# A change to a kernel

A Trainium2 kernel in raw Bass. Each change is traced through the code before it is run; then its result is given, and at the end why.

## The inputs

From the reference program:

~~~python
kernel_name = 'mk_macaron_d1_jaxref_r8_473f1d'
~~~

The reference program's inputs, by name, type and shape:

~~~text
L0_attn_x: float32 [8, 512, 128]
L0_attn_Wq: float32 [128, 1024]
L0_attn_Wk: float32 [128, 1024]
L0_attn_Wv: float32 [128, 1024]
L0_attn_Wb: float32 [128, 8]
L0_attn_Wa: float32 [128, 8]
L0_attn_Wo: float32 [1024, 128]
L0_attn_ln1_w: float32 [128]
L0_attn_ln1_b: float32 [128]
L0_attn_ln2_w: float32 [128]
L0_attn_ln2_b: float32 [128]
L0_attn_W1: float32 [128, 512]
L0_attn_b1: float32 [512]
L0_attn_W2: float32 [512, 128]
L0_attn_b2: float32 [128]
L0_ffn_w1_w: float32 [512, 128]
L0_ffn_w1_s: float32 [512]
L0_ffn_w2_w: float32 [512, 128]
L0_ffn_w2_s: float32 [512]
L0_ffn_h1_w: float32 [512, 512]
L0_ffn_h1_s: float32 [512]
L0_ffn_h2_w: float32 [512, 512]
L0_ffn_h2_s: float32 [512]
L0_ffn_w3_w: float32 [128, 512]
L0_ffn_w3_s: float32 [128]
~~~

## The kernel

This version passes the check below. Parts that the changes do not touch are left out, as marked.

~~~python
from contextlib import ExitStack
import concourse.bass as bass
from concourse import mybir
B, T, D, H, HID = 8, 512, 128, 8, 512
C = 128
NC = T // C
U = NC * H
KB = HID // 128
BS = 32
NBLK = C // BS
EPS_LN, EPS_L2 = 1e-5, 1e-6
NEG = -1e30
# ... lines 13 to 25 stand in the diff
    return (b, c) == (B - 1, NC - 1)
def build_program(nc, d):
    f32, f32r, bf16, i32 = mybir.dt.float32, mybir.dt.float32r, mybir.dt.bfloat16, mybir.dt.int32
    ALU, ACT, AX = mybir.AluOpType, mybir.ActivationFunctionType, mybir.AxisListType
    ctx = ExitStack()
    with ctx:
        def sb(name, shape, dt=f32):
            return ctx.enter_context(nc.sbuf_tensor(name, shape, dt))
        def sem(name):
            return ctx.enter_context(nc.semaphore(name))
# ... lines 36 to 75 left out
        V = sb("V", [128, U, 128])
        KD = sb("KD", [128, U - H, 128])
        KT = sb("KT", [128, U, 128])
        QET = sb("QET", [128, U, 128])
        R = sb("R", [128, U, 128])
        MT = sb("MT", [128, U, 128])
        TB = sb("TB", [128, U, 64])
        state = sb("state", [128, H, 128])
        gated1 = TB[:, :, :].rearrange("p (k a) b -> p k (a b)", k=KB)
# ... lines 85 to 114 left out
        bank = [ctx.enter_context(nc.psum_tensor(f"bank{i}", [128, 512], f32)) for i in range(8)]
        def heads(bk):
            return bk[:, :].rearrange("p (h n) -> p h n", h=4)
# ... lines 118 to 123 left out
        def layer_bank(n, b, part):
            return (0, 2, 0, 2)[part] if (n, b) == ("f1", 1) else (4, 0, 4, 2)[part]
# ... lines 126 to 161 left out
        F = {"f1": ffn_sems("f1"), "f2": ffn_sems("f2")}
# ... lines 163 to 186 left out
        b_out, b_in = sem("b_out"), sem("b_in")
        b_init, b_prod, b_R = sem("b_init"), sem("b_prod"), sem("b_R")
        b_Tout, b_Rout = sem("b_Tout"), sem("b_Rout")
        b_TB, b_Rin = sem("b_TB"), sem("b_Rin")
        j_full, j_dve, j_act = sem("j_full"), sem("j_dve"), sem("j_act")
        s_ks, s_rhs = sem("s_ks"), sem("s_rhs")
        s_w, s_wc = sem("s_w"), sem("s_wc")
        s_up, s_S = sem("s_up"), sem("s_S")
        s_o, s_oc = sem("s_o"), sem("s_oc")
# ... lines 196 to 221 stand in the diff
            def rows_of(x, b):
                return x[bass.ds(b, 1), :, :].rearrange("o (c p) n -> p (o c) n", p=128)
            def load_xin(b):
                if not isinstance(b, int) or b > 0:
                    sp.wait_ge(F["f1"]["tr"], b)
                sp.dma_start(xin[:, :, :], rows_of(d["x"], b)).then_inc(ld_x, 16)
            def load_x1(b):
                if not isinstance(b, int) or b > 0:
                    sp.wait_ge(x1_moved, b)
                sp.dma_start(x1[:, :, :], rows_of(d["x"], b)).then_inc(ld_x1, 16)
            load_xin(0)
            for dst, src in ((cols[:, :], d["cols"]), (w1[:, :], d["w1T"]), (w2[:, :], d["w2T"])):
                sp.dma_start(dst, src).then_inc(ld_w, 16)
            for dst, src in ((h1[:, :, :], d["h1T"].rearrange("(k p) n -> p k n", p=128)),
# ... lines 236 to 239 left out
                sp.dma_start(dst, src).then_inc(ld_h, 16)
            load_x1(0)
            for dst, src in ((wba[:, 0:H], d["Wb"]), (wba[:, H:], d["Wa"]),
# ... lines 243 to 246 left out
                sp.dma_start(dst, src).then_inc(ld_a, 16)
# ... lines 248 to 254 left out
            def blocks(b, c):
                sp.wait_ge(p_dk, b * 2 * NC + 2 * c + 2)
                for p in range(NBLK):
                    r = slice(BS * p, BS * p + BS)
                    sp.dma_start(blocks_out[p, H * c:H * c + H, :, :].rearrange("u j i -> j u i"),
                                 R[r, H * c:H * c + H, r]).then_inc(b_out, 16)
# ... lines 261 to 268 left out
            def k_store(b, c):
                sp.wait_ge(k_turned, (b - 1) * NC + c + 1)
                sp.dma_start(k_rows[c, :, :], R[:, H * c:H * c + H, :].rearrange("p h n -> p (h n)")).then_inc(k_out, 16)
# ... lines 272 to 293 left out
            def e_load(b, c):
                if c == 1:
                    sp.wait_ge(e_out, 16 * b)
                    sp.wait_ge(F["f1"]["hid"], KB * min(b + 2, B))
# ... lines 298 to 326 left out
            def back(b):
# ... lines 328 to 334 left out
                for p, col in ((0, 0), (2, 0), (1, BS)):
                    sp.dma_start(TB[BS * p:BS * p + BS, :, col:col + BS],
                                 t_back[p, :, :, :].rearrange("u i c -> i u c")).then_inc(b_TB, 16)
                sp.wait_ge(b_Rout, b * 16 + 16)
                for p in range(NBLK):
                    r = slice(BS * p, BS * p + BS)
                    sp.dma_start(R[r, :, r], r_back[p, :, :, :].rearrange("u c i -> c u i")).then_inc(b_Rin, 16)
# ... lines 342 to 353 left out
            for t in range(1, B - 2):
                P(t), load_x1(t + 1), load_xin(t + 2), back(t), scaled_rows(t), rows(t + 1), store(t - 1), grow_in(t + 1, 0)
            P(B - 2), load_x1(B - 1), back(B - 2), scaled_rows(B - 2), rows(B - 1), store(B - 3), grow_in(B - 1, 0)
            P(B - 1), back(B - 1), scaled_rows(B - 1), store(B - 2), store(B - 1)
            sp.wait_ge(st_out, B * 16)
        @block.gpsimd
        def _(pool):
# ... lines 361 to 376 left out
            def scaled_k0(c):
                u = slice(H * c, H * c + H)
# ... lines 379 to 381 left out
                pool.tensor_tensor(KD[:, u, :], krow[c], kds[:, u].unsqueeze(2).to_broadcast([128, H, 128]), ALU.mult
# ... lines 383 to 388 left out
            def norm(b, g):
                heads_of = slice(H if g == NC else 0, H if g == 0 else 2 * H)
# ... lines 391 to 394 left out
            def mask(s, b, c):
                u = slice(H * c, H * c + H)
# ... lines 397 to 400 left out
            def scaled_k(s, b, c):
                u = slice(H * c, H * c + H)
# ... lines 403 to 406 left out
                pool.tensor_tensor(KD[:, u, :], krow[c],
                                   kds[:, u].unsqueeze(2).to_broadcast([128, H, 128]), ALU.mult).then_inc(p_kd, 1)
            def scaled_q(b, c):
                u = slice(H * c, H * c + H)
                pool.wait_ge(e_in, 16 * ((b - 1) * (NC - 1) + c))
                pool.wait_ge(p_kq, b * 2 * NC + 2 * c + 2)
                pool.tensor_tensor(QET[:, u, :], QET[:, u, :], erow.rearrange("p (h n) -> p h n", h=H), ALU.mult
# ... lines 414 to 416 left out
            def invert(b):
# ... lines 418 to 420 left out
                for j in range(BS - 1):
# ... lines 422 to 425 left out
                    pool.tensor_tensor(prod, A3[:, j, j + 1:].unsqueeze(2).to_broadcast([128, n, m]),
                                       T3[:, j:j + 1, 0:m].to_broadcast([128, n, m]), ALU.mult).then_inc(b_prod, 1)
# ... lines 428 to 430 left out
                pool.tensor_tensor(A3, T3.rearrange("q i c -> q c i"),
                                   ones[:, :].unsqueeze(2).to_broadcast([128, BS, BS]), ALU.mult).then_inc(b_R, 1)
# ... lines 433 to 459 left out
            for t in range(1, B - 1):
                SP(t - 1, t)
            SP(B - 2, B - 1), SP(B - 1, None)
        @block.vector
        def _(dve):
            def rsqrt(done, b, x, y, ta, tb):
# ... lines 466 to 468 left out
                dve.tensor_scalar(y.bitcast(i32), ta.bitcast(i32), -1, 0x5F3759DF, ALU.mult, ALU.add).then_inc(done, 1)
                for i in range(3):
                    dve.wait_ge(done, n + 3 * i + 2)
                    dve.tensor_tensor(ta, y, y, ALU.mult).then_inc(done, 1)
                    dve.wait_ge(done, n + 3 * i + 3)
                    dve.scalar_tensor_tensor(out=tb, in0=ta, scalar=-0.5, in1=x, op0=ALU.mult, op1=ALU.mult
                                             ).then_inc(done, 1)
                    dve.wait_ge(done, n + 3 * i + 4)
                    dve.scalar_tensor_tensor(out=y, in0=tb, scalar=1.5, in1=y, op0=ALU.add, op1=ALU.mult
                                             ).then_inc(done, 1)
            def moments(s, b, x, eps=EPS_LN):
# ... lines 480 to 487 left out
                dve.tensor_scalar(s.mean[:, :], s.mean[:, :], 0.5, None, ALU.mult)
                dve.tensor_scalar(s.ve[:, :], s.tb[:, :], 1.0 / D, eps, ALU.mult, ALU.add)
                dve.scalar_tensor_tensor(out=s.ta[:, :], in0=s.ta[:, :], scalar=0.25, in1=s.ta[:, :],
                                         op0=ALU.mult, op1=ALU.mult).then_inc(s.sq, 1)
                dve.wait_ge(s.sq, b + 1)
                dve.tensor_tensor(s.ve[:, :], s.ve[:, :], s.ta[:, :], ALU.add).then_inc(s.var, 1)
            def normed(s, b, x, out):
                dve.wait_ge(s.newton, b * RSQRT_STEPS + RSQRT_STEPS)
                for c in range(NC):
                    last = dve.tensor_scalar(out[:, c, :], x[:, c, :], s.mean[:, c:c + 1], s.rs[:, c:c + 1],
                                             ALU.subtract, ALU.mult)
# ... lines 499 to 504 left out
            def LN_F1(b):
                dve.wait_ge(ld_x, b * 16 + 16)
                layernorm(ln_f["f1"], b, xin, xin)
# ... lines 508 to 518 left out
            def gating(n, b, o):
# ... lines 520 to 522 left out
                dve.scalar_tensor_tensor(out=gated(n, b)[:, o, :], in0=bank[gate_bank(n, b, o) + 1][:, :], scalar=s2[:, o:o + 1],
                                         in1=gate_out(n, b, o), op0=ALU.mult, op1=ALU.mult).then_inc(f["hid"], 1)
            def result(n, b, x):
                f = F[n]
                dve.wait_ge(f["l4"], b + 1)
                dve.tensor_tensor(xn[:, :, :], heads(bank[4]), s3row[:, :].unsqueeze(1).to_broadcast([128, NC, D]),
                                  ALU.mult).then_inc(f["sc"], 1)
# ... lines 530 to 536 left out
            def N_rows(b, out, first, done):
                s = ln_n
                dve.wait_ge(s.newton, b * RSQRT_STEPS + RSQRT_STEPS)
                for c in range(NC):
                    last = dve.tensor_scalar(out[:, c, :], x1[:, c, :], s.mean[:, c:c + 1], s.rs2[:, first + c:first + c + 1],
                                             ALU.subtract, ALU.mult)
# ... lines 543 to 547 left out
            def N_moments(b):
# ... lines 549 to 553 left out
                dve.tensor_scalar(s.v2[:, NC:], s.ve[:, :], 1.0 + EPS_LN, EPS_LN * EPS_LN, ALU.mult, ALU.add).then_inc(n_v2, 1)
            def gates_abs(b):
                dve.wait_ge(n_logit, b + 1)
                z = logit_bank(b)[:, 0:NC * 2 * H]
                dve.tensor_scalar(lz[:, :], z, -1.0, None, ALU.mult).then_inc(n_abs, 1)
                dve.wait_ge(n_abs, b * 2 + 1)
                dve.tensor_tensor(absz[:, :], z, lz[:, :], ALU.max).then_inc(n_abs, 1)
            def gates_log(b):
                dve.wait_ge(n_ln, b + 1)
                z4 = logit_bank(b)[:, 0:NC * 2 * H].rearrange("p (c s h) -> p c s h", c=NC, s=2)
                l4 = lz[:, :].rearrange("p (c s h) -> p c s h", c=NC, s=2)
                for s, dst in ((0, lgb), (1, lga)):
                    last = dve.scalar_tensor_tensor(out=dst[:, :].rearrange("p (c h) -> p c h", c=NC), in0=z4[:, :, s, :],
                                                    scalar=0.0, in1=l4[:, :, s, :], op0=ALU.min, op1=ALU.subtract)
                last.then_inc(n_lg, 1)
            def cumulated(b):
                dve.wait_ge(n_g, b + 1)
                if b > 0:
                    dve.wait_ge(g_out, b * 16)
                dve.tensor_copy(gT[:, :], logit_bank(b)[0:U, 4 * U:4 * U + C]).then_inc(n_gT, 1)
                dve.tensor_copy(gn[:, :], logit_bank(b)[:, 2 * U:4 * U]).then_inc(n_gn, 1)
                dve.wait_ge(n_lg, b + 1)
                dve.tensor_tensor(biasj[:, :], lgb[:, :], logit_bank(b)[:, 2 * U:3 * U], ALU.subtract).then_inc(n_bias, 1)
                dve.wait_ge(n_bias, b + 1)
                dve.tensor_tensor(kdl[:, :], biasj[:, :], gn[:, U:2 * U], ALU.add).then_inc(p_kdl, 1)
            def carry(b):
                dve.wait_ge(p_gexp, b + 1)
                dve.tensor_scalar(egn[:, :], eg_n[:, :], -1.0, None, ALU.mult)
# ... lines 582 to 588 left out
            def squares(b, g):
# ... lines 590 to 596 left out
                dve.tensor_tensor(bsq[:, lo:hi, :], bst[:, lo:hi, 1::3], bst[:, lo:hi, 1::3], ALU.mult).then_inc(p_ss1, 1)
                dve.wait_ge(p_ss1, k + 1)
                dve.scalar_tensor_tensor(out=bss[:, lo:hi, :], in0=bsq[:, lo:hi, :], scalar=64.0, in1=bst[:, lo:hi, 2::3],
                                         op0=ALU.mult, op1=ALU.add).then_inc(p_ss2, 1)
# ... lines 601 to 603 left out
            def unit_k(b, c):
                dve.wait_ge(p_norm, (b - 1) * NG + c + 1)
                dve.tensor_tensor(krow[c], krow[c], rnorm[:, 0:H].unsqueeze(2).to_broadcast([128, H, 128]), ALU.mult
# ... lines 607 to 611 left out
                dve.transpose(R[:, H * c:H * c + H, :].rearrange("p h n -> p (h n)"), krow[c].rearrange("p h n -> p (h n)")
                              ).then_inc(k_turned, 1)
            def unit_q(b, c):
                u = slice(H * c, H * c + H)
                n = (b - 1) * NC + c
                dve.wait_ge(p_norm, (b - 1) * NG + c + 2)
                dve.tensor_tensor(QET[:, u, :], QET[:, u, :], rnorm[:, H:].unsqueeze(2).to_broadcast([128, H, 128]), ALU.mult
# ... lines 619 to 630 left out
            def norms0(x):
                done = (a_sq, a_sk)[x]
                dve.wait_ge(done, 1)
                dve.tensor_tensor(bsq0, bst0[:, :, 1::3], bst0[:, :, 1::3], ALU.mult).then_inc(done, 1)
                dve.wait_ge(done, 2)
                dve.scalar_tensor_tensor(out=bsq0, in0=bsq0, scalar=64.0, in1=bst0[:, :, 2::3],
                                         op0=ALU.mult, op1=ALU.add).then_inc(done, 1)
# ... lines 638 to 643 left out
            def unit_k0(c):
                dve.wait_ge(a_knorm, RSQRT_STEPS)
                dve.tensor_tensor(krow[c], krow[c], rnorm0[:, 1, c, :].unsqueeze(2).to_broadcast([128, H, 128]), ALU.mult
                                  ).then_inc(p_unit, 1)
            def mask0(c):
                u = slice(H * c, H * c + H)
# ... lines 650 to 653 left out
            def decayed_k0(c):
                dve.wait_ge(d_exp, c + 1)
                for g in range(2):
                    u = slice(H * c + 4 * g, H * c + 4 * g + 4)
                    dve.wait_ge(p_kk, 2 * c + g + 1)
                    dve.tensor_tensor(R[:, u, :], heads(bank[(4, 6)[g]]), MT[:, u, :], ALU.mult).then_inc(p_dk, 1)
            def decayed_q0(c):
                for g in range(2):
                    u = slice(H * c + 4 * g, H * c + 4 * g + 4)
                    dve.wait_ge(p_kq, 2 * c + g + 1)
                    dve.tensor_tensor(MT[:, u, :], heads(bank[(5, 2)[g]]), MT[:, u, :], ALU.mult).then_inc(p_dq, 1)
            def scaled_q0(c):
                u = slice(H * c, H * c + H)
                dve.wait_ge(d_eg, c)
                dve.wait_ge(p_trc, 2 * NC + 2 * c + 2)
                dve.tensor_tensor(QET[:, u, :], qT, QET[:, u, :], ALU.mult).then_inc(p_qe, 1)
            def P_alone():
# ... lines 671 to 683 left out
                dve.memset(TB[0:BS, :, BS:2 * BS], 0.0).then_inc(a_TB, 1)
                F1_result(1), decayed_q0(0), N_moments(1), decayed_q0(1), scaled_q0(1), N_newton(1), N_rows(1, xn1, NC, ln_n.rows)
                decayed_q0(2), scaled_q0(2), N_rows(1, n0, 0, n_n0), decayed_q0(3), scaled_q0(3)
            def decayed_k(b, c, g):
                u = slice(H * c + 4 * g, H * c + 4 * g + 4)
                dve.wait_ge(d_exp, b * NC + c + 1)
                dve.wait_ge(p_kk, b * 2 * NC + 2 * c + g + 1)
                dve.tensor_tensor(R[:, u, :], heads(bank[6 + g]), MT[:, u, :], ALU.mult).then_inc(p_dk, 1)
            def decayed_q(b, c, g):
                u = slice(H * c + 4 * g, H * c + 4 * g + 4)
                dve.wait_ge(p_kq, b * 2 * NC + 2 * c + g + 1)
                dve.tensor_tensor(MT[:, u, :], heads(bank[6 + g]), MT[:, u, :], ALU.mult).then_inc(p_dq, 1)
            def M_result(b):
                dve.wait_ge(m_xab2, b + 1)
                if b > 0:
                    dve.wait_ge(st_out, b * 16)
                dve.wait_ge(m_down, b + 1)
                dve.tensor_tensor(x2[:, :, :], heads(bank[6]), x1m[:, :, :], ALU.add).then_inc(m_x2, 1)
            def move(b):
                if b > 0:
                    dve.wait_ge(m_x2, b)
# ... lines 705 to 714 stand in the diff
                    u = H * c + 4 * g + h
                    last = dve.scalar_tensor_tensor(out=V[:, u, :], in0=heads(bank[g])[:, h, :], scalar=egn[:, u:u + 1],
                                                    in1=V[:, u, :], op0=ALU.mult, op1=ALU.add)
                last.then_inc(s_rhs, 1)
            def new_state(b, c, g):
                dve.wait_ge(s_up, b * 6 + 2 * c + g + 1)
                if c == 0:
                    dve.tensor_copy(state[:, 4 * g:4 * g + 4, :], heads(bank[g])).then_inc(s_S, 1)
                    return
                for h in range(4):
                    hh = 4 * g + h
                    last = dve.scalar_tensor_tensor(out=state[:, hh, :], in0=state[:, hh, :],
                                                    scalar=egC[:, H * c + hh:H * c + hh + 1],
                                                    in1=heads(bank[g])[:, h, :], op0=ALU.mult, op1=ALU.add)
                last.then_inc(s_S, 1)
            def attended(b, c):
                dve.wait_ge(s_y, b * NC + c + 1)
                if c == 0:
                    dve.wait_ge(x1_moved, b + 1)
                dve.tensor_tensor(xa[:, c, :], bank[2][:, 0:D], xa[:, c, :], ALU.add).then_inc(s_xa, 1)
# ... lines 735 to 741 stand in the diff
                if p == 1:
# ... lines 743 to 749 stand in the diff
                    squares(p, c)
                if c < NC - 1:
                    new_state(s, c, 0), new_state(s, c, 1)
                if p is not None:
                    decayed_k(p, c - 1, 0), unit_k(p, c), decayed_k(p, c - 1, 1)
                    if c < NC - 1:
                        unit_q(p, c - 1)
                attended(s, c)
            def SP(s, p, f1):
# ... lines 759 to 782 left out
            LN_F1(0)
            dve.wait_ge(ld_w, 3 * 16)
            for o in range(KB):
                gating("f1", 0, o)
            dve.wait_ge(ld_h, 5 * 16)
            dve.tensor_scalar(s3row[:, :], s3row[:, :], 0.5, None, ALU.mult).then_inc(F["f2"]["sc"], 1)
            dve.wait_ge(F["f2"]["sc"], 1)
            unit_blocks(0), LN_F1(1)
            F1_result(0), N_moments(0), N_newton(0), N_rows(0, xn1, NC, ln_n.rows), gating("f1", 1, 0), N_rows(0, n0, 0, n_n0)
# ... lines 792 to 812 stand in the diff
            for o in range(KB):
# ... lines 814 to 820 stand in the diff
            for o in range(KB):
                gating("f2", B - 1, o)
            result("f2", B - 1, x2)
        @block.scalar
        def _(act):
            def input_T(n, b):
                act.wait_ge(F[n]["tr"], b + 1)
                act.activation(xT[:, :], bank[0][:, :], ACT.Copy).then_inc(F[n]["xT"], 1)
            def silus_F(n, b, blocks=ALL):
# ... lines 830 to 832 left out
                for o in blocks:
# ... lines 834 to 836 left out
                    act.activation(gate_out(n, b, o), bank[gate_bank(n, b, o)][:, :], ACT.Silu, scale=s1[:, o:o + 1]
                                   ).then_inc(f["silu"], 1)
            def gelus2(n, b, pair):
                for i in range(2):
                    o = 2 * pair + i
                    act.wait_ge(F[n]["l2"], b * KB + o + 1)
                    act.activation(other[n][:, o, :], bank[layer_bank(n, b, pair) + i][:, :], ACT.Gelu, scale=sh1[:, o:o + 1]
                                   ).then_inc(F[n]["g2"], 1)
            def gelus3(n, b, pair):
                for i in range(2):
                    o = 2 * pair + i
# ... lines 848 to 857 stand in the diff
            def N_logs(b):
                act.wait_ge(n_abs, b * 2 + 2)
                act.activation(ez[:, :], absz[:, :], ACT.Exp, scale=-1.0).then_inc(n_exp, 1)
                act.wait_ge(n_exp, b + 1)
                act.activation(lz[:, :], ez[:, :], ACT.Ln, bias=1.0).then_inc(n_ln, 1)
            def exps(b):
                act.wait_ge(n_gn, b + 1)
                if b > 0:
                    act.wait_ge(p_carry, b)
# ... lines 867 to 873 left out
            def F2_late(b):
                for s in range(FFN_SLOTS):
# ... lines 876 to 879 left out
                    if s in LATE_SLOTS:
                        joined(b + 1, LATE_SLOTS.index(s))
            def F2(b, with_join, with_n):
                for s in range(FFN_SLOTS):
# ... lines 884 to 887 left out
                    if with_join and s in JOIN_SLOTS:
                        joined(b + 1, JOIN_SLOTS.index(s))
# ... lines 890 to 903 left out
            def silu(b, c, i):
# ... lines 905 to 908 left out
                u = slice(H * c + 4 * (i % 2), H * c + 4 * (i % 2) + 4)
                dst = (QET[:, u, :], krow[c][:, 4 * (i % 2):4 * (i % 2) + 4, :], V[:, u, :])[i // 2]
                act.activation(dst, heads(bank[4 + n % 2]), ACT.Silu).then_inc(p_silu, 1)
            def copy_T(b, c, g):
                u = slice(H * c + 4 * g, H * c + 4 * g + 4)
                act.wait_ge(p_tr, 4 * NC + g + 1)
                act.activation(KT[:, u, :], heads(bank[6 + g]), ACT.Copy).then_inc(p_trc, 1)
            def solved(b, c, g):
                u = slice(H * c + 4 * g, H * c + 4 * g + 4)
                act.wait_ge(s_w, b * 8 + 2 * c + g + 1)
                act.activation(V[:, u, :], heads(bank[g]), ACT.Copy).then_inc(s_wc, 1)
            def output_T(b, c, g):
                act.wait_ge(s_o, b * 8 + 2 * c + g + 1)
                act.activation(oT[:, 4 * g:4 * g + 4, :], heads(bank[2 + g]), ACT.Copy).then_inc(s_oc, 1)
            def M_input(b):
                act.wait_ge(m_tr, b + 1)
                act.activation(xT[:, :], bank[0][:, :], ACT.Identity, scale=ln2w, bias=ln2b).then_inc(m_xT, 1)
# ... lines 926 to 929 left out
            def silus0(c, x):
                for g in range(2):
                    n = place(0, c, 2 * x + g)
                    act.wait_ge(p_proj, n + 1)
                    dst = krow[c][:, 4 * g:4 * g + 4, :] if x == 1 else V[:, H * c + 4 * g:H * c + 4 * g + 4, :]
                    act.activation(dst, heads(bank[lone_bank(n)]), ACT.Silu).then_inc(p_silu, 1)
            def copies0(x, c):
                for g in range(2):
# ... lines 938 to 940 left out
                    dst = KT[:, H * c + 4 * g:H * c + 4 * g + 4, :] if x else qT[:, 4 * g:4 * g + 4, :]
                    act.activation(dst, heads(bank[lone_turn(x, g)]), ACT.Copy).then_inc(p_trc, 1)
            def unit_q0(c):
                act.wait_ge(a_qnorm, RSQRT_STEPS)
                for h in range(H):
                    u = H * c + h
                    last = act.activation(V[:, u, :], V[:, u, :], ACT.Copy, scale=rnorm0[:, 0, c, h:h + 1])
                last.then_inc(a_unit, 1)
            def growth0(c):
                u = slice(H * c, H * c + H)
                act.wait_ge(a_rows[c], 16)
                act.activation(QET[:, u, :], QET[:, u, :], ACT.Exp).then_inc(d_eg, 1)
            def P_alone():
                silus_F("f1", 1, (3,))
                for c in range(NC):
                    silus0(c, 1)
                exps(0), decays(0, 0), copies0(1, 0), decays(0, 1), copies0(1, 1), decays(0, 2), copies0(1, 2), copies0(1, 3)
                decays(0, 3)
                act.wait_ge(p_kd, NC - 1)
                gelus2("f1", 1, 0), gelus2("f1", 1, 1)
                for c in range(NC):
                    silus0(c, 0)
                for c in range(1, NC):
                    growth0(c)
# ... lines 965 to 981 stand in the diff
                        exps(1)
            def SP_step(s, p, c, f1):
                if p is not None:
                    silu(p, c, 2), silu(p, c, 3)
                solved(s, c, 0), solved(s, c, 1)
                if p is not None:
                    decays(p, c - 1), silu(p, c, 0), silu(p, c, 1)
                output_T(s, c, 0), output_T(s, c, 1)
                if p is not None:
# ... lines 991 to 1016 left out
            for t in range(1, B - 1):
                SP(t - 1, t, t + 1), F1(t + 1), F2(t - 1, True, True)
            SP(B - 2, B - 1, None)
            input_T("f2", B - 2)
            act.wait_ge(q_out, 16 * NC * (B - 1))
            silus_F("f2", B - 2), F2_late(B - 2)
            SP(B - 1, None, None)
            input_T("f2", B - 1), silus_F("f2", B - 1), F2(B - 1, False, False)
        @block.tensor
        def _(pe):
            def transposes(rows, done, bk=0):
                for c in range(NC):
                    last = pe.transpose(bank[bk][:, 128 * c:128 * c + 128], rows[:, c, :], ident[:, :])
                last.then_inc(done, 1)
            def half_layer(w, src, k, pair, bk, done):
                for i in range(2):
                    o = 2 * pair + i
                    last = pe.matmul(bank[bk + i][:, :], w[:, k, 128 * o:128 * o + 128], src[:, k, :],
# ... lines 1035 to 1037 left out
            def down(w, src, k, done):
                for c in range(NC):
                    last = pe.matmul(bank[4][:, 128 * c:128 * c + 128], src[:, k, 128 * c:128 * c + 128], w[:, k, :],
# ... lines 1041 to 1046 left out
            def layer1(n, b, o):
# ... lines 1048 to 1055 left out
                bk = gate_bank(n, b, o)
                for w, bk in ((w1, bk), (w2, bk + 1)):
                    pe.matmul(bank[bk][:, :], w[:, 128 * o:128 * o + 128], xT[:, :], start=True, stop=True
                              ).then_inc(f["gate"], 1)
            def slot(n, b, s):
                f, part, k = F[n], s // KB, s % KB
                if part == 0:
                    pe.wait_ge(f["hid"], b * KB + (KB if (n, b) == ("f1", 1) else k + 1))
                if part == 2:
                    pe.wait_ge(f["g2"], b * KB + (2 if k == 0 else k + 1))
                if part < 2:
                    half_layer(h1, gated(n, b), k, part, layer_bank(n, b, part), f["l2"])
                elif part < 4:
                    half_layer(h2, other[n], k, part - 2, layer_bank(n, b, part), f["l3"])
# ... lines 1070 to 1084 left out
                    slot("f1", b, s)
                    if s >= FFN_SLOTS - 2 * NC:
                        keys_queries(b - 1, (s - FFN_SLOTS + 2 * NC) // 2, s % 2)
            def F2(b, started, join_slots, with_n):
                for o in range(2 if started else 0, KB):
                    layer1("f2", b, o)
                for s in range(FFN_SLOTS):
                    if s == 0 and started:
                        pe.wait_ge(F["f1"]["sc"], b + 3)
                    if s in join_slots:
# ... lines 1095 to 1101 stand in the diff
                        N_T(b + 2)
                    if with_n and s == 13:
                        N_logits(b + 2)
                    if with_n and s == 17:
                        N_sums(b + 2)
            def N_T(b):
                pe.wait_ge(ln_n.rows, b + 1)
                transposes(xn1, n_tr, turn_bank(b))
            def N_logits(b):
                pe.wait_ge(n_nT, b + 1)
# ... lines 1112 to 1128 left out
                    pe.wait_ge(p_unit, b * NC + c + 1)
                pe.wait_ge(p_dk, b * 2 * NC + 2 * c - 1 + g)
                for h in range(4):
                    last = pe.transpose(bank[6 + g][:, 128 * h:128 * h + 128], krow[c][:, 4 * g + h, :], ident[:, :])
                last.then_inc(p_tr, 1)
            def keys_keys(b, c, g):
                if at_end(b, c):
                    pe.wait_ge(p_trc, 4 * NC + g + 1)
                elif g == 0:
                    pe.wait_ge(k_in[c % 2], 16 * NBLK * (2 * (b - 1) + c // 2 + 1))
# ... lines 1139 to 1145 stand in the diff
                last.then_inc(p_kk, 1)
            def keys_queries(b, c, g):
                if c == NC - 1 and g == 0:
                    pe.wait_ge(q_in[1], 16 * NBLK * b)
                if c == 0 and g == 0:
                    pe.wait_ge(q_in[0], 16 * NBLK * (NC - 1) * b)
                    pe.wait_ge(m_x2, b)
                    pe.wait_ge(p_dk, b * 2 * NC + 2 * NC)
                if c > 0:
                    pe.wait_ge(p_dq, b * 2 * NC + 2 * c - 1 + g)
# ... lines 1156 to 1165 left out
            def solve(b, c, g):
                if c > 0:
                    pe.wait_ge(s_rhs, b * 6 + 2 * (c - 1) + g + 1)
                for h in range(4):
                    u = H * c + 4 * g + h
                    last = pe.matmul(heads(bank[g])[:, h, :], R[:, u, :], V[:, u, :], start=True, stop=True)
# ... lines 1172 to 1190 left out
                    u = H * c + 4 * g + h
                    last = pe.matmul(heads(bank[2 + g])[:, h, :], V[:, u, :], MT[:, u, :],
                                     start=(c == 0 and h == 0), stop=True, skip_group_check=True)
                last.then_inc(s_o, 1)
            def attend(b, c):
                for g in range(2):
                    pe.wait_ge(s_oc, b * 8 + 2 * c + g + 1)
                    for h in range(4):
                        hh = 4 * g + h
# ... lines 1200 to 1207 stand in the diff
                early = p is None or p == 1
                if not early:
# ... lines 1210 to 1225 stand in the diff
            def SP_step(s, p, c, f1):
# ... lines 1227 to 1235 stand in the diff
                    update(s, c, 0), update(s, c, 1)
                elif p is not None:
                    proj(p, c, 0), proj(p, c, 1)
                if p is not None:
                    keys_keys(p, c - 1, 0), keys_keys(p, c - 1, 1)
                if c < NC - 1 and p is not None:
                    proj(p, c, 0), proj(p, c, 1)
                output(s, c, 0), output(s, c, 1)
                if p is not None:
                    proj(p, c, 4), proj(p, c, 5)
# ... lines 1246 to 1292 left out
            def turn0(x, c):
# ... lines 1294 to 1301 left out
                for g in range(2):
                    for h in range(4):
                        src = krow[c][:, 4 * g + h, :] if x else V[:, H * c + 4 * g + h, :]
                        last = pe.transpose(bank[lone_turn(x, g)][:, 128 * h:128 * h + 128], src, ident[:, :])
# ... lines 1306 to 1333 left out
            def P_alone():
# ... lines 1335 to 1351 left out
                f1_slots(*range(11, 4 * KB))
                turn0(0, 0)
                f1_slots(*range(4 * KB, FFN_SLOTS))
                keys_queries0(0)
                turn0(0, 1), proj0(0, 2), keys_queries0(1)
                turn0(0, 2), proj0(1, 2), keys_queries0(2)
                turn0(0, 3), proj0(2, 2), keys_queries0(3), proj0(3, 2), N_T(1)
                N_logits(1)
                pe.wait_ge(p_silu, 6 * NC)
# ... lines 1361 to 1368 stand in the diff
                    if f1 is not None and 0 < o < 3:
                        pe.wait_ge(F["f1"]["hid"], f1 * KB + o + 2)
                    pe.matmul(bank[o][:, :], wm1[:, 128 * o:128 * o + 128], xT[:, :], start=True, stop=True
                              ).then_inc(m_up, 1)
            def M_down(b, p):
                if p is not None:
                    pe.wait_ge(p_dk, p * 2 * NC + 2 * NC)
                for k in range(KB):
                    pe.wait_ge(m_gelu, b * KB + k + 1)
                    for c in range(NC):
                        last = pe.matmul(bank[6][:, 128 * c:128 * c + 128], hid[1][:, k, 128 * c:128 * c + 128], wm2[:, k, :],
                                         start=(k == 0 and c == 0), stop=(k == KB - 1), skip_group_check=True)
                last.then_inc(m_down, 1)
            def hold(bk):
                pe.matmul(bk[:, 0:1], ident[:, :], ident[:, 0:1], start=True, stop=True)
            def join_waits(b, k):
# ... lines 1385 to 1424 stand in the diff
            for o in range(KB):
                layer1("f1", 0, o)
            pe.wait_ge(ld_h, 5 * 16)
            for s in range(FFN_SLOTS):
                slot("f1", 0, s)
            input_T("f1", 1)
            for o in range(3):
                layer1("f1", 1, o)
            N_T(0)
# ... lines 1434 to 1438 left out
            for t in range(1, B - 1):
                SP(t - 1, t, t + 1), F1(t + 1), F2(t - 1, True, JOIN_SLOTS, True)
            SP(B - 2, B - 1, None)
            input_T("f2", B - 2), F2(B - 2, False, LATE_SLOTS, False)
            SP(B - 1, None, None)
            input_T("f2", B - 1), F2(B - 1, False, (), False)
def kernel(**inputs):
# ... lines 1446 to 1462 left out
    for name, v in host.items():
        arrays["in_" + name] = np.ascontiguousarray(v)
        aps[name] = nc.dram_tensor("in_" + name, v.shape, mybir.dt.from_np(v.dtype), kind="ExternalInput").ap()
    aps["out"] = nc.dram_tensor("out_x", (B, T, D), mybir.dt.float32, kind="ExternalOutput").ap()
# ... lines 1467 to 1469 left out
~~~

## The check

Each version is built for the chip and then run in the instruction-level simulator with its race detector on. The run must end, and the outputs must be finite and agree with the reference within bounds. A version can fail by a data race, a semaphore race, a deadlock, NaN or inf, wrong values, a read of memory that it has not written, or a refusal by the build. The simulator fills memory that was never written with NaN and refuses most reads of bytes that still belong to an earlier tile.

## Change 1, to the kernel above

~~~diff
--- before.py
+++ after.py
@@ -13,13 +13,14 @@
 RSQRT_STEPS = 11
 ALL = range(KB)
 FFN_SLOTS = 5 * KB
-JOIN_SLOTS = [6, 8, 10, 12, 14, 16, 18]
-LATE_SLOTS = [10, 12, 14, 16, 17, 18, 19]
+JOIN_SLOTS = [6, 9, 12, 16]
+LATE_SLOTS = [11, 13, 16, 18]
+JOINS = 4
+COPIES = (0, 2, 5, 7)
 ALONE = ([(c, i) for c in range(NC) for i in (2, 3)] + [(c, i) for c in range(NC) for i in (0, 1)]
          + [(c, i) for c in range(NC) for i in (4, 5)])
 STEP_ORDER = (2, 3, 0, 1, 4, 5)
 NG = NC + 1
-JOIN_BANKS = (6, 7)
 def place(b, c, i):
     return ALONE.index((c, i)) if b == 0 else 6 * c + STEP_ORDER.index(i)
 def at_end(b, c):
@@ -196,26 +197,9 @@
         s_y, s_xa = sem("s_y"), sem("s_xa")
         m_tr, m_xT, m_up, m_gelu, m_down = (sem("m_" + k) for k in ("tr", "xT", "up", "gelu", "down"))
         m_xab, m_xab2, m_x2 = sem("m_xab"), sem("m_xab2"), sem("m_x2")
-        STEPS = [(("p32", (0, 0)), ("p32", (1, 0))), (("p32", (0, 1)), ("p32", (1, 1))),
-                 (("r32", (0, 0)), ("r32", (1, 0))), (("r32", (0, 1)), ("t32", (0, 0))),
-                 (("t32", (0, 1)), ("r32", (1, 1))), (("p64", 0), ("p64", 1)),
-                 (("p64", 2), ("r64", 0)), (("p64", 3), ("r64", 1)), (("r64", 2), ("r64", 3))]
-        NS = len(STEPS)
-        AHEAD = NS - 2
-        def join_result(k, side, banks):
-            kind, part = STEPS[k][side]
-            bk = bank[banks[side]]
-            if kind in ("p64", "r64"):
-                u = slice(8 * part, 8 * part + 8)
-                src = bk[:, :].rearrange("p (u n) -> p u n", u=8)
-                return (src[64:128], TB[64:128, u, :], -1.0) if kind == "p64" else (src[0:64], R[0:64, u, 64:128], 1.0)
-            pair, half = part
-            u = slice(16 * half, 16 * half + 16)
-            e, o = slice(64 * pair, 64 * pair + 32), slice(64 * pair + 32, 64 * pair + 64)
-            src = bk[:, :].rearrange("p (u n) -> p u n", u=16)
-            if kind == "p32":
-                return src[o], TB[o, u, 0:32], -1.0
-            return (src[o], TB[o, u, 0:32], 1.0) if kind == "t32" else (src[e], R[e, u, o], 1.0)
+        NS = 9
+        def units_of(x, n):
+            return bank[6 + x][:, :].rearrange("p (u n) -> p u n", u=n)
         block = ctx.enter_context(nc.Block())
         @block.sync
         def _(sp):
@@ -705,10 +689,20 @@
                 dve.wait_ge(n_n0, b + 1)
                 dve.tensor_copy(xa[:, :, :], n0[:, :, :])
                 dve.tensor_copy(x1m[:, :, :], x1[:, :, :]).then_inc(x1_moved, 1)
-            def joined(b, k, banks=JOIN_BANKS):
-                src, dst, factor = join_result(k, 0, banks)
-                dve.wait_ge(j_full, b * 2 * NS + 2 * k + 1)
-                dve.tensor_scalar(dst, src, factor, None, ALU.mult).then_inc(j_dve, 1)
+            def joined(b, k):
+                for x in range(2):
+                    half, first = slice(16 * x, 16 * x + 16), slice(16 * x, 16 * x + 8)
+                    dve.wait_ge(j_full, b * 2 * JOINS + 2 * k + x + 1)
+                    if k == 0:
+                        dve.tensor_scalar(TB[32:64, half, 0:32], units_of(x, 16)[32:64], -1.0, None, ALU.mult).then_inc(j_dve, 1)
+                    if k == 1:
+                        dve.tensor_copy(R[0:32, half, 32:64], units_of(x, 16)[0:32]).then_inc(j_dve, 1)
+                        if x == 0:
+                            dve.tensor_copy(TB[32:64, half, 0:32], units_of(x, 16)[32:64]).then_inc(j_dve, 1)
+                    if k == 2:
+                        dve.tensor_scalar(TB[64:128, first, :], units_of(x, 8)[64:128], -1.0, None, ALU.mult).then_inc(j_dve, 1)
+                    if k == 3:
+                        dve.tensor_copy(R[0:64, first, 64:128], units_of(x, 8)[0:64]).then_inc(j_dve, 1)
             def rhs(b, c, g):
                 dve.wait_ge(s_ks, b * 6 + 2 * (c - 1) + g + 1)
                 for h in range(4):
@@ -735,7 +729,7 @@
             def SP_first(s, p):
                 if p is not None:
                     unit_blocks(p)
-                joined(s, AHEAD), new_state(s, 0, 0)
+                new_state(s, 0, 0)
                 if p is not None:
                     squares(p, 0)
                 new_state(s, 0, 1)
@@ -743,7 +737,7 @@
                     LN_F1(2)
                 if p is not None:
                     unit_k(p, 0)
-                joined(s, AHEAD + 1), attended(s, 0)
+                attended(s, 0)
             def SP_step(s, p, c):
                 rhs(s, c, 0), rhs(s, c, 1)
                 if p is not None:
@@ -792,21 +786,21 @@
             gates_abs(0), gating("f1", 1, 1), move(0), gates_log(0), gating("f1", 1, 2), cumulated(0)
             P_alone()
             gates_abs(1), gates_log(1), cumulated(1)
-            for k in range(AHEAD):
+            for k in range(JOINS):
                 joined(0, k)
             carry(0)
             for t in range(1, B - 2):
                 SP(t - 1, t, t + 1)
                 F1_end(t + 1)
                 gating("f2", t - 1, 2), gating("f2", t - 1, 3), N(t + 1)
-                joined(t, 0), joined(t, 1), LN_F1(t + 2), joined(t, 2), joined(t, 3)
-                gates_abs(t + 1), joined(t, 4), gates_log(t + 1), joined(t, 5), cumulated(t + 1), joined(t, 6)
+                joined(t, 0), LN_F1(t + 2), joined(t, 1), joined(t, 2)
+                gates_abs(t + 1), gates_log(t + 1), joined(t, 3), cumulated(t + 1)
                 result("f2", t - 1, x2)
             SP(B - 3, B - 2, B - 1), F1_end(B - 1)
             gating("f2", B - 3, 2), gating("f2", B - 3, 3), N(B - 1)
-            for k in range(4):
+            for k in range(3):
                 joined(B - 2, k)
-            gates_abs(B - 1), joined(B - 2, 4), gates_log(B - 1), joined(B - 2, 5), cumulated(B - 1), joined(B - 2, 6)
+            gates_abs(B - 1), gates_log(B - 1), joined(B - 2, 3), cumulated(B - 1)
             result("f2", B - 3, x2)
             SP(B - 2, B - 1, None)
             decayed_q(B - 1, 0, 0), decayed_q(B - 1, 0, 1)
@@ -814,7 +808,7 @@
                 gating("f2", B - 2, o)
             for c in range(1, NC):
                 decayed_q(B - 1, c, 0), decayed_q(B - 1, c, 1)
-            for k in range(AHEAD):
+            for k in range(JOINS):
                 joined(B - 1, k)
             result("f2", B - 2, x2)
             SP(B - 1, None, None)
@@ -848,10 +842,20 @@
                     act.wait_ge(F[n]["l3"], b * KB + o + 1)
                     act.activation(own[n][:, o, :], bank[layer_bank(n, b, 2 + pair) + i][:, :], ACT.Gelu, scale=sh2[:, o:o + 1]
                                    ).then_inc(F[n]["g3"], 1)
-            def joined(b, k, banks=JOIN_BANKS):
-                src, dst, factor = join_result(k, 1, banks)
-                act.wait_ge(j_full, b * 2 * NS + 2 * k + 2)
-                act.activation(dst, src, ACT.Copy, scale=factor).then_inc(j_act, 1)
+            def joined(b, k):
+                for x in range(2):
+                    half, second = slice(16 * x, 16 * x + 16), slice(16 * x + 8, 16 * x + 16)
+                    act.wait_ge(j_full, b * 2 * JOINS + 2 * k + x + 1)
+                    if k == 0:
+                        act.activation(TB[96:128, half, 0:32], units_of(x, 16)[96:128], ACT.Copy, scale=-1.0).then_inc(j_act, 1)
+                    if k == 1:
+                        act.activation(R[64:96, half, 96:128], units_of(x, 16)[64:96], ACT.Copy).then_inc(j_act, 1)
+                        if x == 1:
+                            act.activation(TB[32:64, half, 0:32], units_of(x, 16)[32:64], ACT.Copy).then_inc(j_act, 1)
+                    if k == 2:
+                        act.activation(TB[64:128, second, :], units_of(x, 8)[0:64], ACT.Copy, scale=-1.0).then_inc(j_act, 1)
+                    if k == 3:
+                        act.activation(R[0:64, second, 64:128], units_of(x, 8)[64:128], ACT.Copy).then_inc(j_act, 1)
             def N_T(b):
                 act.wait_ge(n_tr, b + 1)
                 act.activation(nT[:, :], bank[turn_bank(b)][:, :], ACT.Identity, scale=ln1w, bias=ln1b).then_inc(n_nT, 1)
@@ -965,17 +969,15 @@
                 gelus3("f1", 1, 0), unit_q0(0), gelus3("f1", 1, 1), copies0(0, 0), unit_q0(1), unit_q0(2), copies0(0, 1)
                 silus0(0, 2), unit_q0(3), copies0(0, 2), silus0(1, 2), copies0(0, 3), silus0(2, 2), silus0(3, 2), N_T(1)
                 N_logs(1), silu(1, 0, 2), silu(1, 0, 3), joined(0, 0), silu(1, 0, 0), joined(0, 1), silu(1, 0, 1)
-                for k in range(2, AHEAD):
-                    joined(0, k)
+                joined(0, 2), joined(0, 3)
             def SP_first(s, p):
                 solved(s, 0, 0), solved(s, 0, 1)
                 early = p is None or p == 1
                 if not early:
                     silu(p, 0, 2), silu(p, 0, 3)
-                joined(s, AHEAD)
                 if not early:
                     silu(p, 0, 0), silu(p, 0, 1)
-                output_T(s, 0, 0), output_T(s, 0, 1), joined(s, AHEAD + 1)
+                output_T(s, 0, 0), output_T(s, 0, 1)
                 if p is not None:
                     silu(p, 0, 4), silu(p, 0, 5)
                     if p == 1:
@@ -1095,7 +1097,7 @@
                         join_waits(b + 1, join_slots.index(s))
                     slot("f2", b, s)
                     if s in join_slots:
-                        join(b + 1, join_slots.index(s), JOIN_BANKS)
+                        join(b + 1, join_slots.index(s))
                     if not started and join_slots and s < 2 * NC - 2:
                         keys_queries(b + 1, 1 + s // 2, s % 2)
                     if with_n and s == 11:
@@ -1139,7 +1141,8 @@
                 if c > 0:
                     pe.wait_ge(p_dk, b * 2 * NC + 2 * c - 1 + g)
                 else:
-                    pe.wait_ge((j_dve, j_act)[g], b * NS)
+                    pe.wait_ge(j_dve, b * NS)
+                    pe.wait_ge(j_act, b * NS)
                 for h in range(4):
                     u = H * c + 4 * g + h
                     last = pe.matmul(heads(bank[6 + g])[:, h, :], KT[:, u, :], KT[:, u, :], start=True, stop=True)
@@ -1200,8 +1203,8 @@
                         last = pe.matmul(bank[2][:, 0:D], oT[:, hh, :], wo[:, hh, :], start=(hh == 0), stop=(hh == H - 1))
                 last.then_inc(s_y, 1)
             def SP_first(s, p):
-                pe.wait_ge(j_dve, s * NS + AHEAD)
-                pe.wait_ge(j_act, s * NS + AHEAD)
+                pe.wait_ge(j_dve, s * NS + NS - 1)
+                pe.wait_ge(j_act, s * NS + NS - 1)
                 if p is not None:
                     pe.wait_ge(n_bias, s + 2)
                 solve(s, 0, 0), solve(s, 0, 1)
@@ -1210,16 +1213,13 @@
                     pe.wait_ge(F["f1"]["sc"], p + 1)
                     pe.wait_ge(F["f2"]["sc"], p)
                     proj(p, 0, 2), proj(p, 0, 3)
-                join(s, AHEAD, JOIN_BANKS)
                 update(s, 0, 0)
                 if not early:
                     proj(p, 0, 0)
                 update(s, 0, 1)
                 if not early:
                     proj(p, 0, 1)
-                join_waits(s, AHEAD + 1)
                 output(s, 0, 0), output(s, 0, 1)
-                join(s, AHEAD + 1, JOIN_BANKS)
                 if p is not None:
                     proj(p, 0, 4), proj(p, 0, 5)
                 attend(s, 0)
@@ -1227,9 +1227,9 @@
                 state_keys(s, c, 0), state_keys(s, c, 1)
                 if p is not None:
                     proj(p, c, 2), proj(p, c, 3)
-                if c < 3:
-                    pe.wait_ge(j_act, s * NS + AHEAD + c)
-                    pe.wait_ge(j_dve, s * NS + AHEAD + c)
+                if c == 2:
+                    pe.wait_ge(j_act, s * NS + NS)
+                    pe.wait_ge(j_dve, s * NS + NS)
                 solve(s, c, 0), solve(s, c, 1)
                 state_queries(s, c, 0), state_queries(s, c, 1)
                 if c < NC - 1:
@@ -1361,8 +1361,7 @@
                 pe.wait_ge(p_dq, 2 * NC)
                 proj(1, 0, 2), proj(1, 0, 3), N_sums(1)
                 lone_join(0), proj(1, 0, 0), lone_join(1), proj(1, 0, 1)
-                for k in range(2, AHEAD):
-                    lone_join(k)
+                lone_join(2), lone_join(3)
             def M_up(b, f1):
                 pe.wait_ge(m_xT, b + 1)
                 for o in range(KB):
@@ -1385,40 +1384,38 @@
                 if k == 0:
                     pe.wait_ge(b_TB, b * 3 * 16 + 3 * 16)
                     pe.wait_ge(p_dq, b * 2 * NC + 2 * NC)
-                if k == 2:
+                if k == 1:
                     pe.wait_ge(b_Rin, b * 4 * 16 + 4 * 16)
                 if k > 0:
-                    pe.wait_ge(j_dve, b * NS + k)
-                    pe.wait_ge(j_act, b * NS + k)
-            def join_one(k, side, i, banks):
-                kind, part = STEPS[k][side]
-                bk = bank[banks[side]]
-                if kind in ("p64", "r64"):
-                    u = 8 * part + i
-                    col = slice(64 * i, 64 * i + 64)
-                    if kind == "p64":
-                        return pe.matmul(bk[64:128, col], R[0:64, u, 64:128], TB[0:64, u, :], start=True, stop=True)
-                    return pe.matmul(bk[0:64, col], TB[64:128, u, :], R[64:128, u, 64:128], start=True, stop=True)
-                pair, half = part
-                e, o = slice(64 * pair, 64 * pair + 32), slice(64 * pair + 32, 64 * pair + 64)
-                u = 16 * half + i
-                col = slice(32 * i, 32 * i + 32)
-                if kind == "p32":
-                    return pe.matmul(bk[o, col], R[e, u, o], TB[e, u, 0:32], start=True, stop=True)
-                if kind == "r32":
-                    return pe.matmul(bk[e, col], TB[o, u, 0:32], R[o, u, o], start=True, stop=True)
-                return pe.matmul(bk[o, col], R[o, u, o], TB[o, u, 0:32], start=True, stop=True)
-            def join(b, k, banks):
-                count = 8 if k > 4 else 16
-                for i in range(count):
-                    for side in range(2):
-                        last = join_one(k, side, i, banks)
-                        if i == count - 1:
-                            last.then_inc(j_full, 1)
+                    pe.wait_ge(j_dve, b * NS + COPIES[k])
+                    pe.wait_ge(j_act, b * NS + COPIES[k])
+            def join(b, k):
+                for x in range(2):
+                    for i in range(16):
+                        u = 16 * x + i
+                        if k < 2:
+                            col = slice(32 * i, 32 * i + 32)
+                            for e in (0, 64):
+                                e, o = slice(e, e + 32), slice(e + 32, e + 64)
+                                if k == 0:
+                                    last = pe.matmul(bank[6 + x][o, col], R[e, u, o], TB[e, u, 0:32], start=True, stop=True)
+                                else:
+                                    last = pe.matmul(bank[6 + x][e, col], TB[o, u, 0:32], R[o, u, o], start=True, stop=True)
+                            if k == 1:
+                                last = pe.matmul(bank[6 + x][32:64, col], R[32:64, u, 32:64], TB[32:64, u, 0:32], start=True, stop=True)
+                        else:
+                            u = 16 * x + i // 2 + 8 * (i % 2)
+                            col = slice(64 * (i // 2), 64 * (i // 2) + 64)
+                            out = (slice(64, 128), slice(0, 64))[(i + k) % 2]
+                            if k == 2:
+                                last = pe.matmul(bank[6 + x][out, col], R[0:64, u, 64:128], TB[0:64, u, :], start=True, stop=True)
+                            else:
+                                last = pe.matmul(bank[6 + x][out, col], TB[64:128, u, :], R[64:128, u, 64:128], start=True, stop=True)
+                    last.then_inc(j_full, 1)
             def lone_join(k):
                 join_waits(0, k)
                 hold(bank[6])
-                join(0, k, JOIN_BANKS)
+                join(0, k)
             pe.wait_ge(c_pool, 1)
             input_T("f1", 0)
             pe.wait_ge(ld_w, 3 * 16)
~~~

### Trace

1. The diff, hunk by hunk.
 - Constants: seven join slots become four (`JOIN_SLOTS`, `LATE_SLOTS`). `JOINS`, `COPIES` are added; `JOIN_BANKS` goes.
 - `STEPS`, `AHEAD`, `join_result` go; `NS = 9` is literal; `units_of(x, n)` views bank 6 or 7.
 - DVE `joined`: four steps, two halves each; TB, R, j_full, j_dve. `SP_first` loses two `joined` calls; the main program is re-ordered.
 - ACT `joined`: the same with j_act; `P_alone` and `SP_first` follow.
 - PE: F2's call, `keys_keys` waits, `SP_first` and `SP_step` waits, `lone_join` calls, `join_waits`, `join`.

2. Semaphore counts.
 - DVE: k=0 gives 2; k=1 gives 2 at x=0 and 1 at x=1, total 5; k=2 gives 2, total 7; k=3 gives 2, total 9.
 - ACT: 2; then 1 at x=0 and 2 at x=1, total 5; then 7; then 9.
 - `COPIES = (0, 2, 5, 7)` is the total before each step, and 9 is `NS`.
 - j_full: `last.then_inc(j_full, 1)` stands inside `for x`, so 2 per step and 8 per batch. Both readers wait for `b * 2 * JOINS + 2 * k + x + 1`: batch 0, k=0 gives 1 and 2; batch 3, k=2 gives 29 and 30; batch 7, k=3 gives 63 and 64. Only PE increments it. The counts agree.

3. Step k=0, unit by unit. `R[e, u, o]` and `TB[e, u, 0:32]` go to `bank[6 + x][o, col]`, with o = 32:64 and 96:128. The pair `e, o = slice(e, e + 32), slice(e + 32, e + 64)` evaluates its right side first, so e is still an integer there. DVE copies quadrant 1 negated to TB[32:64]; ACT copies quadrant 3 negated to TB[96:128]. These are the old p32 products with factor -1. Reads touch TB[0:32] and TB[64:96], writes the other rows, so a copy of x=0 does not meet the matmuls of x=1.

4. Step k=1. The r32 products go to rows 0:32 and 64:96, the t32 product to 32:64. The old table had t32 only for pair 0, and so has this. t32 and r32 both read TB[32:64, u, 0:32], which the copy later overwrites. Can the copy of half 0 overtake a read? It waits for the half's last matmul, and the Trainium skill's TensorE page says matmuls complete in program order. Half 1 reads units 16 to 31 only. R[0:32, half, 32:64] and R[64:96, half, 96:128] are not read in this step. The diagonal blocks R[o, u, o] come by DMA, and `if k == 1: pe.wait_ge(b_Rin, ...)` moved with their first reader. Closed.

5. Steps k=2 and 3. `u = 16 * x + i // 2 + 8 * (i % 2)`; at k=2, i=0 takes unit 0 to 64:128, i=1 unit 8 to 0:64, i=15 unit 15 to 0:64. DVE reads 64:128 into `first`, ACT reads 0:64 into `second`: a match. At k=3 the index `(i + k) % 2` flips: unit 0 goes to 0:64 (DVE), unit 8 to 64:128 (ACT): a match. ACT now moves data from partitions 0:64 to 64:128 and back. Is the shift legal? Input and output have separate start partitions, both multiples of 64 with 64 partitions, in different memories. Existing `transpose`-free copies give no exact precedent, and the Trainium skill states no ban for ScalarE, so a small risk stays. Columns reach 64·7+64 = 512, one bank exactly.

6. PSUM collisions between readers. Both engines now read the same bank together. k=0: quadrant 1 against 3. k=1, x=0: DVE 0 then 1, ACT 2; x=1: DVE 0, ACT 2 then 1. k=2 and 3: one half each. No quadrant is ever shared, and the Trainium skill's PSUM page measures different quadrants of one bank as clean. PE meanwhile writes the other bank; before the next step it waits for both engines at `COPIES[k]`.

7. PE against itself. Formerly pair 0 and pair 1 went to different banks. At k=0 row tiles 0:32 and 64:96 now write one bank, as do 32:64 and 96:128 at k=1. The same page quotes a vendor rule that different row tiles may not access one bank at the same time, while the measured error was for one bank × quadrant. Here row tile 0 writes quadrant 1 and row tile 64 quadrant 3; at k=1 row tile 32 writes quadrants 0 and 1, row tile 96 quadrant 2. No quadrant gets two row tiles within a step, and steps are parted by waits. At k=2 and 3 all matmuls share one row tile. The measured condition is not met; the vendor's stricter wording leaves a real doubt. Every matmul has `start=True` and none accumulates, so clearing of bits is harmless.

8. Consumers. `SP_first` waits for `s * NS + NS - 1` = 8 on both: DVE's eighth copy is units 0–7, ACT's eighth is units 8–15, which `solve` needs for c=0 and c=1. At `c == 2` the wait for 9 covers units 16–31. `keys_keys` at c=0 writes banks 6 and 7; since each is now read by both engines, it waits for both at `b * NS`. For the last batch `M_down` has no p_dk wait, but the c==2 wait precedes it. Closed.

9. Overwriting R after the joins. `unit_k(p, 0)` transposes into R units 0–7. The removed `joined` calls no longer stand near it, yet `new_state(s, 0, 0)` waits for s_up, whose update PE issues after the solve of chunk 0 and after the copies were awaited. R is covered there. For later chunks part of `unit_k` is left out, but the join now ends earlier than it did.

10. Deadlock, middle trip. PE joins at slots 6, 9, 12, 16; N_logits is at 13 and N_sums at 17. DVE runs `joined(t, 0)`, `LN_F1(t + 2)`, `joined(t, 1)`, `joined(t, 2)`, `gates_abs`, `gates_log`, `joined(t, 3)`, `cumulated`. Slot 12 needs joined 1, slot 16 joined 2, both before `gates_abs`. N_sums's result is consumed by `cumulated`, after joined 3, whose join is issued at 16. No printed cycle. `load_xin(t + 2)` is issued on the sync queue before `back(t)`, so LN_F1 need not wait for join data.

11. First and last batches. `P_alone` issues lone joins 0, 1, 2, 3 with proj(1, 0, 0) and proj(1, 0, 1) between; ACT interleaves `silu(1, 0, 0)` and `silu(1, 0, 1)` in the same places. `hold(bank[6])` follows `join_waits`, so both engines' reads are over. For B-2 the late slots 11, 13, 16, 18 lie after the `keys_queries` at s<6, and DVE finishes decayed_q before its joins. The final SP finds all 9 counts reachable.

12. Some ACT slot lines and the waits of `back` are left out; `NS` kept its value, so counts formed from it still hold. The riskiest new access is two row tiles writing one bank at k=0, closed only as far as the slices `e, o` keep their quadrants apart. No fault was found; the forecast is a pass.

Verdict before the run: it passes the check (chance of passing: 73 in 100).

### Result

The version passed the check. It also gave the right result on a Trainium2 chip.

## Why change 1 passed

A near version failed with a data race:

~~~text
RaceCondition: Single-core race (core 0)
READ(R) without proper synchronization with prior op WRITE(R) that updates b_Rin to 32, but this READ only waited on b_Rin >= 0. The prior op is SDMA packets on HWDGE queue of SP (qSPDynamicHW) engines 0,1,2,3,4,5,6,7,8,9,10,11,12,13,14,15 (#52 on engine 0).
Prior Instruction I-119 :  SP DMACopy out=[dt.float32@R_set+131104:[[4096, 32], [128, 32], [1, 32]]] in=[dt.float32@r_back_set+32768:[[32, 32], [1024, 32], [1, 32]]] queue=qSPDynamicHW mode=Copy oob_is_err=True cce_op=AluOpType.bypass single_packet=False ant_dge_precooked=True  update:S[b_Rin]+=16
[cut]
~~~

From that version to this one:

~~~diff
--- before.py
+++ after.py
@@ -1385,5 +1385,5 @@
                     pe.wait_ge(b_TB, b * 3 * 16 + 3 * 16)
                     pe.wait_ge(p_dq, b * 2 * NC + 2 * NC)
-                if k == 2:
+                if k == 1:
                     pe.wait_ge(b_Rin, b * 4 * 16 + 4 * 16)
                 if k > 0:
~~~

The join could most easily break where steps are merged, because DMA-written data gets an earlier first reader. In the new k=1, `TB[o, u, 0:32], R[o, u, o]` and the product into `bank[6 + x][32:64, col]` both read diagonal blocks of R, which `back` loads with `R[r, :, r]` and `.then_inc(b_Rin, 16)`. The line `if k == 1:` before `pe.wait_ge(b_Rin, b * 4 * 16 + 4 * 16)` puts the wait for all four loads (64 in batch 0) ahead of them. k=0 reads only off-diagonal `R[e, u, o]`, so it needs no such wait.

The near version kept `if k == 2:`. Its message names a write at element offset 131104 = 32·4096 + 32 of R, which is R[32:64, :, 32:64], the p = 1 load that brings b_Rin to 32. The reader is shown as having waited only for `b_Rin >= 0`; the printed part does not name it, and it is likely the first k=1 matmul on those rows. In the earlier kernel `if k == 2:` was right, since `STEPS` put its first `r32` products at index 2.

The rule comes from the code and the message, and the Trainium skill's DMA page agrees: data has landed only once the full increment has arrived.

The trace in hindsight. The forecast was right. Step 4 decided it: it named the diagonal blocks as DMA-written and said the b_Rin wait "moved with their first reader", which is the line the near version lacks. Recounted: copies 2, 5, 7, 9 on each engine, and j_full 64 for the last half of batch 7. The results settle two doubts for this kernel only: the ScalarE partition shift in step 5, and two row tiles in one bank but different quadrants in step 7, since the chip gave the right result. They lift no general rule of the vendor. Steps 8, 9, 10 and 12 rest partly on left-out lines: the call of `M_down`, the rest of `unit_k`, the ACT slot order and the waits in `back`.

To carry over. When join steps are merged or renumbered, find the first step that now reads each DMA-written block, and check that the wait for the full semaphore count stands before that step and not at the old index.
